# A change to a kernel

A Trainium2 kernel in raw Bass. Each change is traced through the code before it is run; then its result is given, and at the end why.

## The inputs

The reference program's inputs, by name, type and shape:

~~~text
x: float32 [16, 64, 256]
ctx_512: float32 [16, 64, 64]
L0_xattn_Wq: float32 [2048, 256]
L0_xattn_w_kc_q: float32 [16, 128, 192]
L0_xattn_w_kc_kv: float32 [16, 128, 64]
L0_xattn_W_qr: float32 [16, 192, 64]
L0_xattn_W_kr: float32 [16, 64, 64]
L0_xattn_Wo: float32 [256, 2048]
L0_ffn_router_w: float32 [16, 256]
L0_ffn_expert_bias: float32 [16]
L0_ffn_gate_proj: float32 [16, 256, 224]
L0_ffn_up_proj: float32 [16, 256, 224]
L0_ffn_down_proj: float32 [16, 224, 256]
~~~

## The kernel

This version passes the check below. Parts that the changes do not touch are left out, as marked.

~~~python
from contextlib import ExitStack
import numpy as np
import concourse.bass as bass
from concourse import mybir
F32 = mybir.dt.float32
F16 = mybir.dt.float16
I32 = mybir.dt.int32
U32 = mybir.dt.uint32
ALU = mybir.AluOpType
ACT = mybir.ActivationFunctionType
AX = mybir.AxisListType
P = 128
B, S, D = 16, 64, 256
L, DC = 64, 64
H, K, CQ, R = 16, 128, 192, 64
E, F, TOPK = 16, 224, 4
T = B * S // P
IC = D // P
FH = F // 2
# ... lines 20 to 34 stand in the diff
            return es.enter_context(nc.sbuf_tensor(name, shape, dt))
        def sem(name):
            return es.enter_context(nc.semaphore(name))
        X = sb("X", [P, T, D])
        XN = sb("XN", [P, T, D])
        XNT = sb("XNT", [P, IC, T * P])
        KVD = sb("KVD", [P, B, DC])
        CN = sb("CN", [P, C_END])
        IDN = CN[:, C_IDN:C_IDN + P]
        RC = CN[:, C_ROPE_C:C_ROPE_C + DC]
# ... lines 45 to 52 stand in the diff
        KVT = sb("KVT", [P, B, L])
        QREG = sb("QREG", [P, H * CQ])
        WQR = QREG[:, NP * CQ:].rearrange("p (q c) -> p q c", q=NP)
        WKR = sb("WKR", [P, NP, P])
        WORK = sb("WORK", [P, 2 * H * K])
        KCA = WORK[:, 0:H * K].rearrange("p (h k) -> p h k", h=H)
# ... lines 59 to 61 left out
        WQ = STAGE[:, 0:H * D].rearrange("p (h i) -> p h i", h=H)
        WO = STAGE[:, H * D:].rearrange("p (h i) -> p h i", h=H)
        WD = STAGE[0:FH, :].rearrange("p (e c i) -> p e c i", e=E, c=2)
        KCKV = sb("KCKV", [P, H, DC])
        CA = sb("CA", [P, H, DC])
        CB = sb("CB", [P, NP, 2, DC])
        EK = sb("EK", [P, H, DC])
        M = sb("M", [P, IC, H, DC])
        N = sb("N", [P, NP, D])
# ... lines 71 to 81 left out
        ST62 = sb("ST62", [P, 6])
        MV2 = sb("MV2", [P, 2])
# ... lines 84 to 91 stand in the diff
        LG = sb("LG", [P, E])
        M8 = sb("M8", [P, 8])
        I8 = sb("I8", [P, 8], U32)
        I4F = sb("I4F", [P, TOPK])
        D4 = sb("D4", [P, TOPK])
# ... lines 97 to 99 left out
        OH = sb("OH", [P, TOPK, E])
        OW = sb("OW", [P, TOPK, E])
        OR = sb("OR", [P, TOPK, E])
        MT = sb("MT", [P, E], F16)
        TRI = sb("TRI", [P, P], F16)
# ... lines 105 to 114 stand in the diff
        CUM = sb("CUM", [P, E, E])
        CI = sb("CI", [P, E])
# ... lines 117 to 133 stand in the diff
        ACT_T = CA[0:FH, :, :].rearrange("p h d -> p (h d)")[:, 0:4 * P].rearrange("p (b c n) -> p b c n", b=2, c=2)
        bank = [es.enter_context(nc.psum_tensor(f"bank{i}", [P, 512], F32)) for i in range(8)]
        ld = {n: sem(f"ld_{n}") for n in ("x0", "x1", "kv", "const", "qr0", "qr1", "kc0", "kc1", "wq0", "wq1", "wq2", "wq3",
                                          "kckv", "wo0", "wo1", "router", "wgu", "wd")}
        setup = sem("setup")
# ... lines 139 to 146 left out
        g_done, g_evac = sem("g_done"), sem("g_evac")
        s_done, max_done, exp_done = sem("s_done"), sem("max_done"), sem("exp_done")
        rcp_done, norm_done = sem("rcp_done"), sem("norm_done")
        pt_done, pt_evac = sem("pt_done"), sem("pt_evac")
        ctx_done, ctx_evac = sem("ctx_done"), sem("ctx_evac")
# ... lines 152 to 174 stand in the diff
            return 16 * (UN // 2 * q + j // 2 + 1)
        def no_tile(t):
# ... lines 177 to 182 stand in the diff
                skip_runtime_bounds_check_because="the table is made of minima with E - 1 and of a count of tiles")
            return list(e)
        def tiles_used(engine):
# ... lines 186 to 191 stand in the diff
            def part(dst, src, g, n):
                h = slice(n * g, n * g + n)
                return sp.dma_start(dst[:, h, :], src[:, h, :])
            for g in range(2):
                part(WQR, wqrp, g, 4).then_inc(ld[f"qr{g}"], 16)
# ... lines 197 to 199 left out
            for g in range(4):
                part(WQ, wq, g, 4).then_inc(ld[f"wq{g}"], 16)
            sp.dma_start(KCKV[:, :, :], kckv).then_inc(ld["kckv"], 16)
            for g in range(2):
                part(WO, woT, g, 8).then_inc(ld[f"wo{g}"], 16)
# ... lines 205 to 237 stand in the diff
                h = slice(T // 2 * u, T // 2 * (u + 1))
                gp.tensor_tensor(RSTD[:, h], VE[:, h], MH[:, :].to_broadcast([P, T // 2]), ALU.pow).then_inc(ln_rstd, 1)
            gp.wait_ge(ld["kv"], 16)
            gp.wait_ge(ld["const"], 16)
            hd = DC // 2
            for lo in (0, hd):
                src = hd - lo
                gp.tensor_tensor(KT1[:, :, lo:lo + hd], KVD[:, :, src:src + hd],
                                 RS[:, lo:lo + hd].unsqueeze(1).to_broadcast([P, B, hd]), ALU.mult).then_inc(ropa, 1)
            gp.wait_ge(ropc, 1)
            def rstd2(t):
                if no_tile(t):
                    return
# ... lines 251 to 317 stand in the diff
                return act.activation(dst, src, ACT.Copy)
            def part(dst, src, g, n):
# ... lines 320 to 354 left out
            def queries(t, g):
                if no_tile(t):
                    return
                act.wait_ge(g_done, 2 * t + g + 1)
                if positive(t):
                    act.wait_ge(s_done, 2 * t)
                evac(GQ[:, 4 * g:4 * g + 4, :], bank[g][:, :].rearrange("p (q n) -> p q n", q=4)).then_inc(g_evac, 1)
            def exp(t, b):
                if no_tile(t):
                    return
                act.wait_ge(max_done, 2 * t + b + 1)
                if positive(t):
                    act.wait_ge(pt_done, 2 * t + b - 1)
                for q in range(NP):
                    to = q if b == 0 else q ^ 1
                    act.activation(PR[:, b, to, :], bank[2 + b][:, q * L:(q + 1) * L], ACT.Exp, bias=NM[:, b, q:q + 1],
                                   accum_out=SM[:, b, to:to + 1]).then_inc(exp_done, 1)
# ... lines 372 to 378 left out
            def latent(t, b):
# ... lines 380 to 387 left out
                evac(to, bank[4 + b][:, :].rearrange("p (j r s) -> p j r s", j=NP // 2, r=2)).then_inc(ctx_evac, 1)
            def xt2(t):
                if no_tile(t):
                    return
# ... lines 392 to 398 stand in the diff
                act.wait_ge(rt, 6 * t + 2)
                act.activation(D4[:, :], D4[:, :], ACT.Exp, accum_out=S4[:, :]).then_inc(top_exp, 1)
# ... lines 401 to 410 stand in the diff
                latent(i, 1)
            queries(0, 0)
# ... lines 413 to 428 stand in the diff
                    return
                act.wait_ge(xg_done, g + 1)
                if positive(g - 1):
                    act.wait_ge(gu_done, g - 1)
                evac(XGT[:, j % 2, :, :], bank[j % 2][:, 0:IC * P].rearrange("p (c n) -> p c n", c=IC)).then_inc(xg_evac, 1)
# ... lines 434 to 449 left out
            def steps(q, ks):
                for k in ks:
                    rows_t(q, k + 1)
                    index(q, k + 1)
                    silu(q, k)
                    act_t(q, k - 1)
            index(0, 0)
# ... lines 457 to 470 stand in the diff
                dve.wait_ge(n_done, j + 1)
                dve.tensor_copy(N[:, 2 * j:2 * j + 2, :],
# ... lines 473 to 508 left out
            def norm(t, b):
                if no_tile(t):
                    return
                u = 2 * t + b
                dve.wait_ge(exp_done, NP * (u + 1))
                dve.reciprocal(RI[:, b, :], SM[:, b, :]).then_inc(rcp_done, 1)
                dve.wait_ge(rcp_done, u + 1)
                dve.tensor_tensor(PR[:, b, :, :], PR[:, b, :, :], RI[:, b, :].unsqueeze(2).to_broadcast([P, NP, L]),
                                  ALU.mult).then_inc(norm_done, 1)
# ... lines 518 to 520 left out
            def residual(t):
                if no_tile(t):
                    return
                dve.wait_ge(out_done, t + 1)
                xt = X[:, bass.ds(t, 1), :].rearrange("p a i -> p (a i)")
                dve.tensor_tensor(xt, bank[6][:, 0:D], xt, ALU.add).then_inc(x1_done, 1)
                wait_alone(x1_done, t + 1)
                dve.bn_stats(ST62[:, :], xt).then_inc(l2_stats, 1)
                wait_alone(l2_stats, t + 1)
                dve.bn_aggr(MV2[:, :], ST62[:, :]).then_inc(l2_aggr, 1)
                dve.wait_ge(l2_aggr, t + 1)
                dve.tensor_scalar(VE2[:, :], MV2[:, 1:2], EPS, None, ALU.add).then_inc(l2_eps, 1)
            def norm2(t):
# ... lines 534 to 550 stand in the diff
                dve.tensor_scalar(D4[:, :], M8[:, 0:TOPK], M8[:, 0:1], None, ALU.subtract).then_inc(rt, 1)
                dve.max_index(I8[:, :], M8[:, :], LG[:, :]).then_inc(rt, 1)
                dve.wait_ge(rt, r + 3)
                dve.tensor_copy(I4F[:, :], I8[:, 0:TOPK]).then_inc(rt, 1)
# ... lines 555 to 562 left out
            def weights_scale(t):
                r = 6 * t
                dve.wait_ge(top_exp, t + 1)
                dve.reciprocal(R4[:, :], S4[:, :]).then_inc(rt, 1)
                dve.wait_ge(rt, r + 6)
                dve.tensor_scalar(W4[:, :], D4[:, :], R4[:, :], None, ALU.mult).then_inc(xtra, 1)
            def weights_place(t):
                dve.wait_ge(xtra, 2 * t + 1)
                dve.tensor_tensor(OW[:, :, :], OH[:, :, :], W4[:, :].unsqueeze(2).to_broadcast([P, TOPK, E]),
# ... lines 572 to 580 stand in the diff
                weights_scale(t)
                weights_place(t)
                weights_sum(t)
# ... lines 584 to 676 stand in the diff
                    return
                dve.wait_ge(gathered[j % UN], nth_gather(q, j))
                if positive(g - UN + 1):
                    dve.wait_ge(scaled, g - UN + 1)
                dve.tensor_copy(WC[:, j % UN:j % UN + 1], XG[:, j % UN, bass.ds(D + e, 1)]).then_inc(wc_done, 1)
# ... lines 682 to 699 left out
            def steps(q, ks):
                e = experts(mybir.EngineType.DVE, UN * q + ks[0] + 1, len(ks))
                for k in ks:
                    weight(q, k + 1, e[k - ks[0]])
                    product(q, k)
                    weigh(q, k - BEHIND)
            weight(0, 0, experts(mybir.EngineType.DVE, 0, 1)[0])
            used = tiles_used(mybir.EngineType.DVE)
            def tail(q, k):
# ... lines 709 to 720 stand in the diff
                pe.wait_ge(ld[f"qr{g // 2}"], 32)
                for q in range(2 * g, 2 * g + 2):
# ... lines 723 to 726 left out
                    for u in HALVES:
                        last = pe.matmul(bank[g][u, o:o + DC], WQR[:, q, P:CQ], WKR[:, q, u], start=True, stop=True)
                last.then_inc(c_done, 1)
            def compressed(g):
                pe.wait_ge(ld[f"kc{g // 2}"], 32)
                pe.wait_ge(c_evac, 3 * g + 3)
                for q in range(2 * g, 2 * g + 2):
                    o = (q % 2) * P
                    for v in range(2):
# ... lines 736 to 738 left out
                        for u in HALVES:
                            last = pe.matmul(bank[4 + g][u, to], KCA[:, 2 * q + v, u], CA[:, 2 * q + v, :],
                                             start=False, stop=True)
                last.then_inc(ek_done, 1)
            def absorbed(g):
                pe.wait_ge(ld[f"wq{g}"], 16)
                pe.wait_ge(ek_evac, g + 1)
                for h in range(4 * g, 4 * g + 4):
                    for c in range(IC):
                        o = (4 * c + h % 4) * DC
                        for u in HALVES:
                            last = pe.matmul(bank[g][u, o:o + DC], WQ[:, h, c * P + u.start:c * P + u.stop], EK[:, h, :],
# ... lines 751 to 792 left out
            def query(t, g, q):
                if no_tile(t):
                    return
                if q == 0 and positive(t):
                    pe.wait_ge(g_evac, 2 * t + g - 1)
                h = 8 * g + 2 * q
                for c in range(IC):
                    last = pe.matmul(bank[g][:, q * P:(q + 1) * P], M[:, c, h:h + 2, :].rearrange("p h d -> p (h d)"),
                                     XNT[:, c, bass.ts(t, P)], start=(c == 0), stop=(c == IC - 1))
                if q == 3:
                    last.then_inc(g_done, 1)
# ... lines 804 to 819 left out
            def transposed(t, b):
# ... lines 821 to 823 left out
                for j in range(4):
                    last = pe.transpose(bank[2 + b][:, j * P:(j + 1) * P],
                                        PR[:, b, 2 * j:2 * j + 2, :].rearrange("p q l -> p (q l)"), IDN)
                last.then_inc(pt_done, 1)
            def attend(t):
                if no_tile(t):
                    return
# ... lines 831 to 839 stand in the diff
                        m = pe.matmul(bank[4 + b][to:to + 64, :],
                                      KR[lo:lo + 64, 2 * t + b, :],
                                      PT[lo:lo + 64, b, :], start=True, stop=True)
                m.then_inc(ctx_done, 2)
            def project(t, q):
                if no_tile(t):
                    return
                if q == 0:
# ... lines 848 to 884 stand in the diff
                route(i - 2)
# ... lines 886 to 908 stand in the diff
                for q in range(4):
                    query(0, g, q)
# ... lines 911 to 925 stand in the diff
                g = UN * q + j
                if outside(g):
                    return
                pe.wait_ge(gathered[j % UN], nth_gather(q, j))
                if positive(g - 1):
                    pe.wait_ge(xg_evac, g - 1)
                for c in range(IC):
                    last = pe.transpose(bank[j % 2][:, c * P:(c + 1) * P], XG[:, j % UN, c * P:(c + 1) * P], IDN)
                last.then_inc(xg_done, 1)
            def gate_up(q, j, e):
# ... lines 936 to 941 left out
                for c in range(IC):
                    last = pe.matmul(bank[2 + j % 2][:, 0:2 * F], XGT[:, j % 2, c, :],
# ... lines 944 to 946 left out
            def turn_act(q, j):
# ... lines 948 to 953 left out
                for c in range(2):
                    last = pe.transpose(bank[4 + j % 2][0:FH, c * P:(c + 1) * P], AC[:, j % 2, c * FH:(c + 1) * FH], IDN)
                last.then_inc(at_done, 1)
            def down(q, j, e):
# ... lines 958 to 963 left out
                for c in range(2):
                    last = pe.matmul(bank[6 + j % 2][:, 0:D], ACT_T[:, j % 2, c, :],
# ... lines 966 to 968 left out
            def steps(q, ks, skip=0):
                e = [None] * skip + experts(mybir.EngineType.PE, UN * q + ks[0] - BEHIND + skip, len(ks) + BEHIND - skip)
                for k in ks:
                    turn(q, k + 1)
                    gate_up(q, k, e[k - ks[0] + BEHIND])
                    turn_act(q, k - 1)
                    down(q, k - BEHIND, e[k - ks[0]])
            turn(0, 0)
            used = tiles_used(mybir.EngineType.PE)
            def tail(q, k):
                e = experts(mybir.EngineType.PE, UN * q + k - BEHIND, BEHIND)
                turn_act(q, k - 1)
# ... lines 981 to 987 stand in the diff
                    with pe.If(used == UN * q + k):
                        tail(q, k)
_OUT = ((B, S, D), "float32")
def kernel(**inputs):
# ... lines 992 to 1000 left out
    cos = np.repeat(np.cos(ang), 2, axis=-1).astype(np.float32)
    sin = np.repeat(np.sin(ang), 2, axis=-1).astype(np.float32)
    sin[:, :DC // 2] *= -1.0
    upto = np.tril(np.ones((E, E), np.float32))
# ... lines 1005 to 1012 stand in the diff
    wkrb = np.zeros((2, R, NP, 2, DC), np.float32)
    for v in range(2):
# ... lines 1015 to 1038 left out
~~~

## The check

Each version is built for the chip and then run in the instruction-level simulator with its race detector on. The run must end, and the outputs must be finite and agree with the reference within bounds. A version can fail by a data race, a semaphore race, a deadlock, NaN or inf, wrong values, a read of memory that it has not written, or a refusal by the build. The simulator fills memory that was never written with NaN and refuses most reads of bytes that still belong to an earlier tile.

## Change 1, to the kernel above

~~~diff
--- before.py
+++ after.py
@@ -20,15 +20,20 @@
 NP = H // 2
 EPS = 1e-5
 HALVES = (slice(0, 64), slice(64, 128))
-XR = D + E
+XR = D + E + 1
+CAP = B * S + P
+SPAN = CAP // P
+ROWS = E * CAP
 NT = (B * S * TOPK - E) // P + E
 UN = 4
-AHEAD = 3
 BEHIND = 2
+XB = 3
+SURE = B * S * TOPK // P // UN
+CH = 4
 NG = -(-(NT + 1) // UN)
 NOWHERE = 8192
 C_IDN, C_ROPE_C, C_ROPE_S, C_HALF, C_IOTA, C_STEP, C_UPTO, C_G, C_TRI, C_END = (
-    int(v) for v in np.cumsum([0, P, DC, DC, 2, P, T, E * E, 1, P]))
+    int(v) for v in np.cumsum([0, P, DC, DC, 2, E, E * T, E * E, 1, P]))
 def build(nc, x, ctxd, const, wqrp, wkrb, kcqT_a, kcqp_b, wq, kckv, woT, rwT, bias, wgu, wd, out):
     with ExitStack() as es:
         def sb(name, shape, dt=F32):
@@ -45,8 +50,7 @@
         RS = CN[:, C_ROPE_S:C_ROPE_S + DC]
         HALF = CN[:, C_HALF:C_HALF + 2]
         IOTA = CN[:, C_IOTA:C_IOTA + E]
-        IOTAP = CN[:, C_IOTA:C_IOTA + P]
-        STEP = CN[:, C_STEP:C_STEP + T]
+        STEP = CN[:, C_STEP:C_STEP + E * T].rearrange("p (e t) -> p e t", e=E)
         UPTO = CN[:, C_UPTO:C_UPTO + E * E].rearrange("p (e f) -> p e f", e=E)
         GCOL = CN[:, C_G:C_G + 1]
         KR = sb("KR", [P, B, DC])
@@ -84,8 +88,8 @@
         VE2 = sb("VE2", [P, 1])
         RSTD2 = sb("RSTD2", [P, 1])
         MH = sb("MH", [P, 1])
-        XE = sb("XE", [P, XR])
-        XN2 = XE[:, 0:D]
+        XE = sb("XE", [P, XB, XR])
+        PADR = sb("PADR", [P, XR])
         XN2C = sb("XN2C", [P, IC, P])
         RW = sb("RW", [P, IC, E])
         BI = sb("BI", [P, E])
@@ -105,10 +109,7 @@
         ONES = sb("ONES", [P, P], F16)
         RUN = sb("RUN", [P, E])
         RK = sb("RK", [P, E])
-        RK4 = sb("RK4", [P, TOPK])
-        PLACE = sb("PLACE", [P, T, TOPK], U32)
-        TOK = sb("TOK", [P, T])
-        EMPTY = sb("EMPTY", [P, P])
+        PLACE = sb("PLACE", [P, XB, TOPK], I32)
         CMP = sb("CMP", [P, E, T])
         TE = sb("TE", [P, E])
         TR = sb("TR", [P, E])
@@ -117,17 +118,16 @@
         FL = sb("FL", [P, 2, E])
         EG = sb("EG", [P, 4])
         TAB = sb("TAB", [1, P], I32)
-        INVT = WORK[:, 0:P]
-        OHC = WORK[:, P:2 * P]
-        OHCT = WORK[:, 2 * P:3 * P]
-        INVZ = sb("INVZ", [P, NT])
-        SLOT = sb("SLOT", [P, NG * UN + AHEAD + BEHIND, 2], U32)
-        IDX = sb("IDX", [P, UN, 2], U32)
+        TABR = sb("TABR", [1, P], I32)
+        CNT = sb("CNT", [1, E], I32)
+        IDX = sb("IDX", [P, UN], U32)
         XG = XN[:, 0:5, :].rearrange("p t i -> p (t i)")[:, 0:UN * XR].rearrange("p (u i) -> p u i", u=UN)
         XGT = XN[:, 5:7, :].rearrange("p t (c n) -> p t c n", c=IC)
         YW = WORK[:, 0:UN * D].rearrange("p (u i) -> p u i", u=UN)
         WC = sb("WC", [P, UN])
         ZERO = sb("ZERO", [P, D])
+        SUMA = M[:, :, :, :].rearrange("p c h d -> p (c h d)").rearrange("p (c i) -> p c i", c=CH)
+        SUMB = N[:, :, :].rearrange("p q i -> p (q i)").rearrange("p (c i) -> p c i", c=CH)
         WGU = sb("WGU", [P, E, IC, 2 * F])
         SG = WORK[:, 3072:3072 + 2 * F].rearrange("p (b f) -> p b f", b=2)
         AC = WORK[:, 3584:3584 + 2 * F].rearrange("p (b f) -> p b f", b=2)
@@ -152,23 +152,24 @@
         out_done, x1_done = sem("out_done"), sem("x1_done")
         l2_stats, l2_aggr, l2_eps, l2_rstd, l2_done = (sem(n) for n in ("l2_stats", "l2_aggr", "l2_eps", "l2_rstd", "l2_done"))
         xt2_done, xt2_evac = sem("xt2_done"), sem("xt2_evac")
-        place_done, place_sent, rk_read = sem("place_done"), sem("place_sent"), sem("rk_read")
-        emptied, slots_loaded = sem("emptied"), sem("slots_loaded")
+        rk_read, place_done, tok_done = sem("rk_read"), sem("place_done"), sem("tok_done")
+        sent = [sem(f"sent{k}") for k in range(XB)]
+        cnt_done, padded, spare = sem("cnt_done"), sem("padded"), sem("spare_tile")
+        acc_done, part_in = [sem("even_done"), sem("odd_done")], [[sem(f"part{a}{c}") for c in range(CH)] for a in range(2)]
+        summed = sem("summed")
         lg_done, lg_read, rt = sem("lg_done"), sem("lg_read"), sem("router_step")
         top_exp, xtra, wt_done = sem("top_exp"), sem("weights_step"), sem("weights_done")
         casts, mt_done, rk_done, rk = sem("casts"), sem("mt_done"), sem("rk_done"), sem("rank_step")
         tb, tab_done, tab_ready = sem("table_step"), sem("tab_done"), sem("tab_ready")
-        slots_ready, row_stored, weight_stored = sem("slots_ready"), sem("row_stored"), sem("weight_stored")
         x1_stored, zeroed = sem("x1_stored"), sem("zeroed")
         idx_ready, gathered = sem("idx_ready"), [sem(f"gathered{k}") for k in range(UN)]
         xg_done, xg_evac = sem("xg_done"), sem("xg_evac")
         scaled, added, merged = sem("scaled"), [sem("added_even"), sem("added_odd")], sem("merged")
         gu_done, silu_done, act_done = sem("gu_done"), sem("silu_done"), sem("act_done")
         at_done, at_evac = sem("at_done"), sem("at_evac")
-        y_done, wc_done, spread = sem("y_done"), sem("wc_done"), sem("spread_step")
-        rows = nc.dram_tensor("rows", (B * S, XR), F32, kind="Internal").ap()
+        y_done, wc_done = sem("y_done"), sem("wc_done")
+        rows = nc.dram_tensor("rows", (ROWS + P, XR), F32, kind="Internal").ap()
         odd = nc.dram_tensor("odd", (B * S, D), F32, kind="Internal").ap()
-        slots = nc.dram_tensor("slots", (E * T * P, 1), F32, kind="Internal").ap()
         def nth_gather(q, j):
             return 16 * (q + j // UN + 1)
         def nth_add(q, j):
@@ -177,6 +178,21 @@
             return isinstance(t, int) and not 0 <= t < T
         def outside(g):
             return isinstance(g, int) and g < 0
+        def row_tiles(engine, g, n):
+            _, e = nc.values_load_multi_w_load_instructions(
+                TABR[0:1, bass.ds(g, n)], engines=(engine,), min_val=0, max_val=ROWS // P,
+                skip_runtime_bounds_check_because="the table is made of minima with the number of tiles of rows")
+            return list(e)
+        def ends(engine, e, n):
+            _, r = nc.values_load_multi_w_load_instructions(
+                CNT[0:1, e:e + n], engines=(engine,), min_val=0, max_val=ROWS - P,
+                skip_runtime_bounds_check_because="an expert has at most as many rows as there are tokens")
+            return list(r)
+        def pad(engine, first, n):
+            engine.wait_ge(cnt_done, 1)
+            engine.wait_ge(setup, 4)
+            for r in ends(engine.engine, first, n):
+                engine.dma_start(rows[bass.ds(r, P), :], PADR[:, :]).then_inc(padded, 16)
         def experts(engine, g, n, least=0, most=E - 1):
             _, e = nc.values_load_multi_w_load_instructions(
                 TAB[0:1, bass.ds(g, n)], engines=(engine,), min_val=least, max_val=most,
@@ -186,6 +202,8 @@
             return experts(engine, P - 1, 1, B * S * TOPK // P, NT)[0]
         def positive(n):
             return not isinstance(n, int) or n > 0
+        def chunk(acc, c):
+            return acc.rearrange("(p t) i -> p (t i)", p=P).rearrange("p (c i) -> p c i", c=CH)[:, c, :]
         block = es.enter_context(nc.Block())
         @block.sync
         def _(sp):
@@ -205,33 +223,57 @@
             sp.dma_start(RW[:, :, :], rwT).then_inc(ld["router"], 16)
             sp.dma_start(BI[:, :], bias).then_inc(ld["router"], 16)
             sp.dma_start(WGU[:, :, :, :], wgu).then_inc(ld["wgu"], 16)
-            sp.wait_ge(casts, 1)
-            sp.dma_start(slots.rearrange("(c s) a -> c (s a)", s=P), EMPTY[:, :]).then_inc(emptied, 16)
             sp.wait_ge(m_done, 4)
             sp.wait_ge(n_done, 4)
             sp.dma_start(WD, wd).then_inc(ld["wd"], 16)
             sp.wait_ge(setup, 2)
             sp.dma_start(odd.rearrange("(t p) i -> p t i", p=P), ZERO[:, :].unsqueeze(1).to_broadcast([P, T, D])).then_inc(zeroed, 16)
-            def store(t):
-                if not no_tile(t):
-                    sp.wait_ge(x1_done, t + 1)
-                    sp.dma_start(out[bass.ts(t, P), :], X[:, bass.ds(t, 1), :].rearrange("p a i -> p (a i)")).then_inc(x1_stored, 16)
-                    sp.wait_ge(l2_done, t + 1)
-                    sp.dma_start(rows[bass.ts(t, P), 0:D], XE[:, 0:D]).then_inc(row_stored, 16)
-                if not no_tile(t - 1):
-                    sp.wait_ge(wt_done, t)
-                    sp.dma_start(rows[bass.ts(t - 1, P), D:XR], XE[:, D:XR]).then_inc(weight_stored, 16)
-            store(0)
-            with sp.Fori(1, T) as t:
-                store(t)
-            store(T)
-            sp.wait_ge(place_sent, 16 * TOPK * T)
-            sp.dma_start(INVT, slots.rearrange("(c s) a -> c (s a)", s=P)).then_inc(slots_loaded, 16)
+            sp.wait_ge(setup, 4)
+            sp.dma_start(rows[ROWS:ROWS + P, :], PADR[:, :]).then_inc(spare, 16)
+            for t in range(T):
+                sp.wait_ge(x1_done, t + 1)
+                sp.dma_start(out[t * P:(t + 1) * P, :], X[:, t, :]).then_inc(x1_stored, 16)
+            pad(sp, 0, E // 2)
+            for k in range(XB):
+                sp.wait_ge(sent[k], 16 * TOPK * len(range(k, T, XB)))
+            sp.wait_ge(padded, 16 * E)
+            sp.wait_ge(spare, 16)
+            sp.wait_ge(tab_ready, 3)
+            used = tiles_used(mybir.EngineType.SP)
+            tiles = rows.rearrange("(a p) i -> a p i", p=P)
+            def load(q, j, tile):
+                g = UN * q + j
+                k = j % UN
+                if positive(g - UN + 1):
+                    sp.wait_ge(xg_done, g - UN + 1)
+                    sp.wait_ge(wc_done, g - UN + 1)
+                    sp.wait_ge(idx_ready, g - UN + 1)
+                sp.dma_start(XG[:, k, :], tiles[bass.ds(tile, 1), :, :].rearrange("a p i -> (a p) i")).then_inc(gathered[k], 16)
+            def steps(q, ks):
+                for k, tile in zip(ks, row_tiles(mybir.EngineType.SP, UN * q + ks[0] + 1, len(ks))):
+                    load(q, k + 1, tile)
+            load(0, 0, row_tiles(mybir.EngineType.SP, 0, 1)[0])
+            steps(0, range(UN))
+            with sp.Fori(1, SURE) as q:
+                steps(q, range(UN))
+            with sp.Fori(SURE, NG) as q:
+                for k in range(UN):
+                    with sp.If(used > UN * q + k):
+                        steps(q, (k,))
+            sp.wait_ge(acc_done[1], 1)
+            for c in range(CH):
+                sp.dma_start(SUMB[:, c, :], chunk(odd, c)).then_inc(part_in[1][c], 16)
+            for c in range(0, CH, 2):
+                sp.wait_ge(summed, c + 1)
+                sp.dma_start(chunk(out, c), SUMA[:, c, :]).then_inc(merged, 16)
+            sp.wait_ge(merged, 16 * CH)
         @block.gpsimd
         def _(gp):
             gp.memset(ZERO[:, :], 0.0).then_inc(setup, 1)
             gp.memset(MH[:, :], -0.5).then_inc(setup, 1)
             gp.memset(CB[:, :, :, :], 0.0).then_inc(cb_zero, 1)
+            gp.memset(PADR[:, 0:D + E], 0.0).then_inc(setup, 1)
+            gp.memset(PADR[:, D + E:XR], float(NOWHERE)).then_inc(setup, 1)
             gp.wait_ge(setup, 2)
             for u in range(2):
                 gp.wait_ge(ln_eps, u + 1)
@@ -251,67 +293,53 @@
                 gp.wait_ge(l2_eps, t + 1)
                 gp.tensor_tensor(RSTD2[:, :], VE2[:, :], MH[:, :], ALU.pow).then_inc(l2_rstd, 1)
             def place(t):
-                gp.wait_ge(emptied, 16)
+                if no_tile(t):
+                    return
+                gp.wait_ge(l2_done, t + 1)
+                gp.wait_ge(wt_done, t + 1)
                 gp.wait_ge(place_done, t + 1)
                 for k in range(TOPK):
-                    gp.indirect_dma_start(out=slots, out_offset=bass.IndirectOffsetOnAxis(ap=PLACE[:, t, k:k + 1], axis=0),
-                                          in_=TOK[:, t:t + 1], in_offset=None).then_inc(place_sent, 16)
-            for t in range(T):
+                    gp.indirect_dma_start(out=rows, out_offset=bass.IndirectOffsetOnAxis(ap=PLACE[:, t % XB, k:k + 1], axis=0),
+                                          in_=XE[:, t % XB, :], in_offset=None).then_inc(sent[t % XB], 16)
+            for t in range(T + 1):
                 rstd2(t)
-                if t >= 2:
-                    place(t - 2)
-            place(T - 2)
-            place(T - 1)
-            gp.wait_ge(row_stored, 16 * T)
-            gp.wait_ge(weight_stored, 16 * T)
+                place(t - 1)
             gp.wait_ge(x1_stored, 16 * T)
             gp.wait_ge(zeroed, 16)
-            gp.wait_ge(tab_ready, 2)
+            gp.wait_ge(tab_ready, 3)
             used = tiles_used(mybir.EngineType.Pool)
-            gp.wait_ge(slots_ready, 1)
             def met(*waits):
                 waits = [(s, n if isinstance(n, int) else gp.to_reg(n)) for s, n in waits if positive(n)]
                 gp.wait_ge(zeroed, 16)
                 for s, n in waits:
                     gp.wait_ge(s, n)
-            def gather(q, j, rows_of):
-                k = j % UN
+            def add(q, j):
                 g = UN * q + j
                 if outside(g):
                     return
-                met((xg_done, g - UN + 1), (wc_done, g - UN + 1), (idx_ready, g - AHEAD + 1))
-                gp.indirect_dma_start(out=XG[:, k, :], out_offset=None, in_=rows,
-                                      in_offset=bass.IndirectOffsetOnAxis(ap=rows_of, axis=0)).then_inc(gathered[k], 16)
-            def add(q, j, rows_of):
-                g = UN * q + j
-                if outside(g):
-                    return
-                met((scaled, g + 1), (added[j % 2], nth_add(q, j - 2)))
+                met((scaled, g + 1), (idx_ready, g + 1), (added[j % 2], nth_add(q, j - 2)))
                 gp.indirect_dma_start(out=out if j % 2 == 0 else odd,
-                                      out_offset=bass.IndirectOffsetOnAxis(ap=rows_of, axis=0),
+                                      out_offset=bass.IndirectOffsetOnAxis(ap=IDX[:, j % UN:j % UN + 1], axis=0),
                                       in_=YW[:, j % UN, :], in_offset=None, bounds_check=B * S - 1, oob_is_err=False,
                                       compute_op=ALU.add).then_inc(added[j % 2], 16)
-            for j in range(AHEAD):
-                gather(0, j, SLOT[:, j, 0:1])
             def steps(q, ks):
                 for k in ks:
-                    gather(q, k + AHEAD, IDX[:, k, 0:1])
-                    add(q, k - BEHIND, IDX[:, k, 1:2])
+                    add(q, k - BEHIND)
             def tail(q, k):
                 for j in (k, k + 1):
-                    met((idx_ready, UN * q + j + 1))
-                    add(q, j - BEHIND, IDX[:, j % UN, 1:2])
-                met(*((added[j % 2], nth_add(q, j - BEHIND)) for j in (k, k + 1)))
-                gp.dma_start(out.rearrange("(p t) i -> p (t i)", p=P), odd.rearrange("(p t) i -> p (t i)", p=P),
-                             accum_op=ALU.add, max_dma_last_dim=8 * D * 4).then_inc(merged, 16)
+                    add(q, j - BEHIND)
+                for j in (k, k + 1):
+                    met((added[j % 2], nth_add(q, j - BEHIND)))
+                    gp.sem_inc(acc_done[j % 2], 1)
             steps(0, range(UN))
-            with gp.Fori(1, NG) as q:
+            with gp.Fori(1, SURE) as q:
+                steps(q, range(UN))
+            with gp.Fori(SURE, NG) as q:
                 for k in range(UN):
                     with gp.If(used > UN * q + k):
                         steps(q, (k,))
                     with gp.If(used == UN * q + k):
                         tail(q, k)
-            gp.wait_ge(merged, 16)
         @block.scalar
         def _(act):
             def evac(dst, src):
@@ -392,7 +420,7 @@
                 act.wait_ge(xt2_done, t + 1)
                 if positive(t):
                     act.wait_ge(lg_done, t)
-                evac(XN2C[:, :, :], bank[4][:, 0:D].rearrange("p (c n) -> p c n", c=IC)).then_inc(xt2_evac, 1)
+                evac(XN2C[:, :, :], bank[7][:, 0:D].rearrange("p (c n) -> p c n", c=IC)).then_inc(xt2_evac, 1)
             def top(t):
                 if no_tile(t):
                     return
@@ -401,10 +429,10 @@
             def step(i):
                 xt2(i - 2)
                 exp(i, 0)
+                exp(i, 1)
                 top(i - 2)
-                exp(i, 1)
+                queries(i + 1, 0)
                 pt(i, 0)
-                queries(i + 1, 0)
                 pt(i, 1)
                 queries(i + 1, 1)
                 latent(i, 0)
@@ -413,16 +441,16 @@
             queries(0, 1)
             for i in range(T + 2):
                 step(i)
-            act.wait_ge(tab_ready, 2)
+            pad(act, E // 2, E // 2)
+            act.wait_ge(tab_ready, 3)
             used = tiles_used(mybir.EngineType.Activation)
-            act.wait_ge(slots_ready, 2)
-            def index(q, k):
-                g = UN * q + k
-                n = nth_add(q, k - UN - BEHIND)
+            def index(q, j):
+                g = UN * q + j
+                act.wait_ge(gathered[j % UN], nth_gather(q, j))
+                n = nth_add(q, j - UN)
                 if positive(n):
-                    act.wait_ge(added[k % 2], n)
-                act.activation(IDX[:, k % UN, :], SLOT[:, bass.ds(g + AHEAD, 1), :].rearrange("p a i -> p (a i)"),
-                               ACT.Copy).then_inc(idx_ready, 1)
+                    act.wait_ge(added[j % 2], n)
+                act.activation(IDX[:, j % UN:j % UN + 1], XG[:, j % UN, D + E:XR], ACT.Copy).then_inc(idx_ready, 1)
             def rows_t(q, j):
                 g = UN * q + j
                 if outside(g):
@@ -457,14 +485,21 @@
             rows_t(0, 0)
             def tail(q, k):
                 act_t(q, k - 1)
-                index(q, k + 1)
             steps(0, range(UN))
-            with act.Fori(1, NG) as q:
+            with act.Fori(1, SURE) as q:
+                steps(q, range(UN))
+            with act.Fori(SURE, NG) as q:
                 for k in range(UN):
                     with act.If(used > UN * q + k):
                         steps(q, (k,))
                     with act.If(used == UN * q + k):
                         tail(q, k)
+            act.wait_ge(acc_done[0], 1)
+            for c in range(CH):
+                act.dma_start(SUMA[:, c, :], chunk(out, c)).then_inc(part_in[0][c], 16)
+            for c in range(1, CH, 2):
+                act.wait_ge(summed, c + 1)
+                act.dma_start(chunk(out, c), SUMA[:, c, :]).then_inc(merged, 16)
         @block.vector
         def _(dve):
             def output_weights(j):
@@ -534,17 +569,20 @@
                 if no_tile(t):
                     return
                 dve.wait_ge(l2_rstd, t + 1)
-                if positive(t):
-                    dve.wait_ge(xt2_done, t)
-                    dve.wait_ge(row_stored, 16 * t)
-                xt = X[:, bass.ds(t, 1), :].rearrange("p a i -> p (a i)")
-                dve.tensor_scalar(XN2[:, :], xt, MV2[:, 0:1], RSTD2[:, :], ALU.subtract, ALU.mult).then_inc(l2_done, 1)
+                k = t % XB
+                if t >= XB:
+                    dve.wait_ge(xt2_done, t - XB + 1)
+                    dve.wait_ge(sent[k], 16 * TOPK * (t // XB))
+                    dve.tensor_scalar(XE[:, k, D + E:XR], XE[:, k, D + E:XR], float(XB * P), None, ALU.add).then_inc(tok_done, 1)
+                dve.tensor_scalar(XE[:, k, 0:D], X[:, t, :], MV2[:, 0:1], RSTD2[:, :], ALU.subtract, ALU.mult).then_inc(l2_done, 1)
             def router(t):
                 if no_tile(t):
                     return
                 r = 6 * t
                 dve.wait_ge(lg_done, t + 1)
-                dve.tensor_tensor(LG[:, :], bank[4][:, D:D + E], BI[:, :], ALU.add).then_inc(lg_read, 1)
+                if not positive(t):
+                    dve.wait_ge(ld["router"], 32)
+                dve.tensor_tensor(LG[:, :], bank[7][:, D:D + E], BI[:, :], ALU.add).then_inc(lg_read, 1)
                 wait_alone(lg_read, t + 1)
                 dve.max(M8[:, :], LG[:, :]).then_inc(rt, 1)
                 dve.wait_ge(rt, r + 1)
@@ -572,9 +610,7 @@
                                   ALU.mult).then_inc(xtra, 1)
             def weights_sum(t):
                 dve.wait_ge(xtra, 2 * t + 2)
-                if positive(t):
-                    dve.wait_ge(weight_stored, 16 * t)
-                dve.tensor_reduce(XE[:, D:XR], OW[:, :, :].rearrange("p k e -> p e k"), AX.X, ALU.add).then_inc(wt_done, 1)
+                dve.tensor_reduce(XE[:, t % XB, D:D + E], OW[:, :, :].rearrange("p k e -> p e k"), AX.X, ALU.add).then_inc(wt_done, 1)
             def weights(t):
                 if no_tile(t):
                     return
@@ -584,93 +620,71 @@
             def tally(t):
                 if no_tile(t):
                     return
-                r = 4 * t
                 if positive(t):
-                    dve.wait_ge(rk, r)
+                    dve.wait_ge(rk, 2 * t)
                 dve.wait_ge(rk_done, t + 1)
-                dve.tensor_tensor(RK[:, :], bank[5][:, 0:E], RUN[:, :], ALU.add).then_inc(rk, 1)
-                dve.wait_ge(rk, r + 1)
-                dve.tensor_tensor(RUN[:, :], bank[5][:, E:2 * E], RUN[:, :], ALU.add).then_inc(rk_read, 1)
-            def rank(t):
-                if no_tile(t):
-                    return
-                r = 4 * t
+                dve.tensor_tensor(RK[:, :], bank[6][:, D + P:D + P + E], RUN[:, :], ALU.add).then_inc(rk, 1)
+                dve.wait_ge(rk, 2 * t + 1)
+                dve.tensor_tensor(RUN[:, :], bank[6][:, D + P + E:D + P + 2 * E], RUN[:, :], ALU.add).then_inc(rk_read, 1)
                 dve.tensor_tensor(OR[:, :, :], OH[:, :, :], RK[:, :].unsqueeze(1).to_broadcast([P, TOPK, E]),
                                   ALU.mult).then_inc(rk, 1)
-                dve.wait_ge(rk, r + 2)
-                dve.tensor_reduce(RK4[:, :], OR[:, :, :], AX.X, ALU.add).then_inc(rk, 1)
-                dve.wait_ge(rk, r + 3)
-                dve.scalar_tensor_tensor(PLACE[:, t, :], I4F[:, :], float(T * P), RK4[:, :], ALU.mult,
-                                         ALU.add).then_inc(place_done, 1)
-                dve.sem_inc(rk, 1)
+                dve.wait_ge(rk, 2 * t + 2)
+                if t >= XB:
+                    dve.wait_ge(sent[t % XB], 16 * TOPK * (t // XB))
+                with nc.allow_low_precision(reason="a sum of one whole number and of zeros is exact"):
+                    dve.tensor_reduce(PLACE[:, t % XB, :], OR[:, :, :], AX.X, ALU.add).then_inc(place_done, 1)
             def step(i, first=False):
-                rank(i - 3)
                 maximum(i, 0)
                 maximum(i, 1)
                 if first:
                     for j in range(4):
                         output_weights(j)
+                residual(i - 1)
+                norm(i, 0)
                 router(i - 2)
-                norm(i, 0)
-                residual(i - 1)
                 norm(i, 1)
                 norm2(i - 1)
                 weights(i - 2)
                 tally(i - 2)
-            dve.memset(EMPTY[:, :], 0.0).then_inc(casts, 1)
             dve.tensor_copy(TRI[:, :], CN[:, C_TRI:C_TRI + P]).then_inc(casts, 1)
             dve.memset(ONES[:, :], 1.0).then_inc(casts, 1)
-            dve.memset(RUN[:, :], 0.0).then_inc(casts, 1)
-            dve.memset(SLOT[:, :, 0], 0).then_inc(casts, 1)
-            dve.memset(SLOT[:, :, 1], NOWHERE).then_inc(casts, 1)
-            dve.tensor_scalar(TOK[:, :], STEP, GCOL, 1.0, ALU.add, ALU.add).then_inc(casts, 1)
-            dve.wait_ge(casts, 7)
-            dve.wait_ge(ld["router"], 32)
+            dve.tensor_copy(RUN[:, :], STEP[:, :, 0]).then_inc(casts, 1)
+            for k in range(XB):
+                dve.tensor_scalar(XE[:, k, D + E:XR], GCOL, float(k * P), None, ALU.add).then_inc(casts, 1)
+            dve.wait_ge(casts, 3 + XB)
             for i in range(T):
                 step(i, first=(i == 0))
-            rank(T - 3)
             router(T - 2)
             weights(T - 2)
             residual(T - 1)
             tally(T - 2)
             norm2(T - 1)
-            rank(T - 2)
             router(T - 1)
+            weights(T - 1)
             tally(T - 1)
-            rank(T - 1)
             dve.wait_ge(rk_read, T)
-            dve.tensor_tensor(CMP[:, :, :], RUN[:, :].unsqueeze(2).to_broadcast([P, E, T]),
-                              STEP.unsqueeze(1).to_broadcast([P, E, T]), ALU.is_gt).then_inc(tb, 1)
+            dve.tensor_copy(CNT[:, :], RUN[0:1, :]).then_inc(cnt_done, 1)
+            dve.tensor_tensor(CMP[:, :, :], RUN[:, :].unsqueeze(2).to_broadcast([P, E, T]), STEP, ALU.is_gt).then_inc(tb, 1)
             dve.wait_ge(tb, 1)
             dve.tensor_reduce(TE[:, :], CMP[:, :, :], AX.X, ALU.add).then_inc(tb, 1)
             dve.wait_ge(tb, 2)
             dve.tensor_tensor(CUM[:, :, :], TE[:, :].unsqueeze(1).to_broadcast([P, E, E]), UPTO, ALU.mult).then_inc(tb, 1)
-            dve.tensor_scalar(TR[:, :], TE[:, :], -1.0, float(T), ALU.mult, ALU.add).then_inc(tb, 1)
+            dve.tensor_scalar(TR[:, :], TE[:, :], -1.0, float(SPAN), ALU.mult, ALU.add).then_inc(tb, 1)
             dve.wait_ge(tb, 4)
             dve.tensor_reduce(CI[:, :], CUM[:, :, :], AX.X, ALU.add).then_inc(tb, 1)
             dve.wait_ge(tb, 5)
             dve.scalar_tensor_tensor(FL[:, 1, :], CI[:, :], GCOL, TR[:, :], ALU.is_le, ALU.mult).then_inc(tb, 1)
             dve.tensor_scalar(FL[:, 0, :], CI[:, :], GCOL, None, ALU.is_le).then_inc(tb, 1)
-            weights_scale(T - 1)
+            dve.tensor_copy(TAB[:, P - 1:P], CI[0:1, E - 1:E]).then_inc(tab_ready, 1)
             dve.wait_ge(tb, 7)
             dve.tensor_reduce(EG[:, 0:2], FL[:, :, :], AX.X, ALU.add).then_inc(tb, 1)
-            weights_place(T - 1)
             dve.wait_ge(tb, 8)
-            dve.tensor_scalar(EG[:, 3:4], EG[:, 1:2], GCOL, float(P), ALU.add, ALU.min).then_inc(tb, 1)
+            dve.tensor_scalar(EG[:, 3:4], EG[:, 1:2], GCOL, float(ROWS // P), ALU.add, ALU.min).then_inc(tb, 1)
             dve.tensor_scalar(EG[:, 2:3], EG[:, 0:1], float(E - 1), None, ALU.min).then_inc(tb, 1)
-            weights_sum(T - 1)
-            dve.wait_ge(tb, 10)
-            dve.tensor_scalar(OHC[:, :], IOTAP, EG[:, 3:4], None, ALU.is_equal).then_inc(spread, 1)
             dve.wait_ge(tab_done, 1)
-            dve.tensor_copy(OHCT[:, :], bank[6][:, P:2 * P]).then_inc(spread, 1)
-            dve.tensor_copy(TAB[:, 0:P - 1], bank[6][0:1, 0:P - 1]).then_inc(tab_ready, 1)
-            dve.tensor_copy(TAB[:, P - 1:P], CI[0:1, E - 1:E]).then_inc(tab_ready, 1)
-            dve.wait_ge(tab_done, 2)
-            dve.tensor_scalar(SLOT[:, 0:NT, 0], bank[5][:, 0:NT], -1.0, 0.0, ALU.add, ALU.max).then_inc(slots_ready, 1)
-            dve.tensor_scalar(INVZ[:, :], bank[5][:, 0:NT], 0.0, float(NOWHERE), ALU.is_equal, ALU.mult).then_inc(tb, 1)
-            dve.wait_ge(tb, 11)
-            dve.scalar_tensor_tensor(SLOT[:, AHEAD + BEHIND:AHEAD + BEHIND + NT, 1], bank[5][:, 0:NT], -1.0, INVZ[:, :],
-                                     ALU.add, ALU.add).then_inc(slots_ready, 1)
+            dve.tensor_copy(TABR[:, :], bank[4][0:1, P:2 * P]).then_inc(tab_ready, 1)
+            dve.tensor_copy(TAB[:, 0:P - 1], bank[4][0:1, 0:P - 1]).then_inc(tab_ready, 1)
+            dve.wait_ge(tab_ready, 3)
             def weight(q, j, e):
                 g = UN * q + j
                 if outside(g):
@@ -709,12 +723,18 @@
                 weigh(q, k - 2)
                 weigh(q, k - 1)
             steps(0, range(UN))
-            with dve.Fori(1, NG) as q:
+            with dve.Fori(1, SURE) as q:
+                steps(q, range(UN))
+            with dve.Fori(SURE, NG) as q:
                 for k in range(UN):
                     with dve.If(used > UN * q + k):
                         steps(q, (k,))
                     with dve.If(used == UN * q + k):
                         tail(q, k)
+            for c in range(CH):
+                for a in range(2):
+                    dve.wait_ge(part_in[a][c], 16)
+                dve.tensor_tensor(SUMA[:, c, :], SUMA[:, c, :], SUMB[:, c, :], ALU.add).then_inc(summed, 1)
         @block.tensor
         def _(pe):
             def rotated(g):
@@ -831,9 +851,6 @@
                 pe.wait_ge(pt_evac, 2 * t + 2)
                 if positive(t):
                     pe.wait_ge(ctx_evac, 2 * t)
-                if positive(t - 1):
-                    pe.wait_ge(lg_read, t - 1)
-                    pe.wait_ge(rk_read, t - 1)
                 for b in range(2):
                     for lo in (0, 64):
                         to = lo if b == 0 else 64 - lo
@@ -848,37 +865,37 @@
                     pe.wait_ge(ctx_evac, 2 * t + 2)
                     if positive(t):
                         pe.wait_ge(x1_done, t)
+                    if positive(t - 1):
+                        pe.wait_ge(rk_read, t - 1)
                 m = pe.matmul(bank[6][:, 0:D], CT[:, q, :], N[:, q, :], start=(q == 0), stop=(q == NP - 1))
                 if q == NP - 1:
                     m.then_inc(out_done, 1)
-            def latents(t, b):
-                return 2 * min(t, T - 1) + b + 1 if isinstance(t, int) else 2 * t + b + 1
             def route(t):
                 if no_tile(t):
                     return
                 pe.wait_ge(l2_done, t + 1)
-                pe.wait_ge(ctx_evac, latents(t + 1, 0))
                 if positive(t):
                     pe.wait_ge(lg_read, t)
                 for c in range(IC):
-                    last = pe.transpose(bank[4][:, c * P:(c + 1) * P], XN2[:, c * P:(c + 1) * P], IDN)
+                    last = pe.transpose(bank[7][:, c * P:(c + 1) * P], XE[:, t % XB, c * P:(c + 1) * P], IDN)
                 last.then_inc(xt2_done, 1)
             def logits(t):
                 if no_tile(t):
                     return
                 pe.wait_ge(xt2_evac, t + 1)
+                if not positive(t):
+                    pe.wait_ge(ld["router"], 32)
                 for c in range(IC):
-                    last = pe.matmul(bank[4][:, D:D + E], XN2C[:, c, :], RW[:, c, :], start=(c == 0), stop=(c == IC - 1))
+                    last = pe.matmul(bank[7][:, D:D + E], XN2C[:, c, :], RW[:, c, :], start=(c == 0), stop=(c == IC - 1))
                 last.then_inc(lg_done, 1)
             def ranks(t):
                 if no_tile(t):
                     return
                 pe.wait_ge(mt_done, t + 1)
-                pe.wait_ge(ctx_evac, latents(t + 1, 1))
                 if positive(t):
                     pe.wait_ge(rk_read, t)
-                pe.matmul(bank[5][:, 0:E], TRI[:, :], MT[:, :], start=True, stop=True)
-                pe.matmul(bank[5][:, E:2 * E], ONES[:, :], MT[:, :], start=True, stop=True).then_inc(rk_done, 1)
+                pe.matmul(bank[6][:, D + P:D + P + E], TRI[:, :], MT[:, :], start=True, stop=True)
+                pe.matmul(bank[6][:, D + P + E:D + P + 2 * E], ONES[:, :], MT[:, :], start=True, stop=True).then_inc(rk_done, 1)
             def step(i, first=False):
                 for q in range(NP):
                     score(i, q)
@@ -886,23 +903,29 @@
                 if first:
                     for j in range(4):
                         output_weights(j)
-                for q in range(NP // 2):
-                    project(i - 1, q)
-                logits(i - 2)
-                for q in range(NP // 2, NP):
-                    project(i - 1, q)
-                ranks(i - 2)
+                if i < T:
+                    for q in range(NP // 2):
+                        project(i - 1, q)
+                    logits(i - 2)
+                    for q in range(NP // 2, NP):
+                        project(i - 1, q)
+                else:
+                    logits(i - 2)
+                    for q in range(NP):
+                        project(i - 1, q)
+                for q in range(4):
+                    query(i + 1, 0, q)
                 transposed(i, 0)
                 for q in range(4):
-                    query(i + 1, 0, q)
+                    query(i + 1, 1, q)
                 transposed(i, 1)
-                for q in range(4):
-                    query(i + 1, 1, q)
+                if not no_tile(i - 1):
+                    pe.wait_ge(x1_done, i)
+                ranks(i - 2)
                 if first:
                     pe.wait_ge(n_evac, 4)
                 attend(i)
             pe.wait_ge(setup, 2)
-            pe.wait_ge(ld["router"], 32)
             for g in range(2):
                 pe.wait_ge(m_evac, 2 * g + 2)
                 pe.wait_ge(xt_evac, 1)
@@ -911,15 +934,11 @@
             for i in range(T + 2):
                 step(i, first=(i == 0))
             pe.wait_ge(tb, 10)
-            pe.matmul(bank[6][0:1, 0:P], EG[:, 2:3], IDN, start=True, stop=True)
-            pe.wait_ge(spread, 1)
-            pe.transpose(bank[6][:, P:2 * P], OHC[:, :], IDN).then_inc(tab_done, 1)
-            pe.wait_ge(spread, 2)
-            pe.wait_ge(slots_loaded, 16)
-            pe.matmul(bank[5][:, 0:NT], INVT[:, :], OHCT[:, 0:NT], start=True, stop=True).then_inc(tab_done, 1)
+            pe.matmul(bank[4][0:1, 0:P], EG[:, 2:3], IDN, start=True, stop=True)
+            pe.matmul(bank[4][0:1, P:2 * P], EG[:, 3:4], IDN, start=True, stop=True).then_inc(tab_done, 1)
             for _ in range(5):
                 pe.matmul(bank[7][:, 0:D], ZERO[:, 0:P], ZERO[:, :], start=True, stop=True)
-            pe.wait_ge(tab_ready, 2)
+            pe.wait_ge(tab_ready, 3)
             pe.wait_ge(ld["wgu"], 16)
             pe.wait_ge(ld["wd"], 16)
             def turn(q, j):
@@ -981,7 +1000,9 @@
                 down(q, k - 2, e[0])
                 down(q, k - 1, e[1])
             steps(0, range(UN), skip=BEHIND)
-            with pe.Fori(1, NG) as q:
+            with pe.Fori(1, SURE) as q:
+                steps(q, range(UN))
+            with pe.Fori(SURE, NG) as q:
                 for k in range(UN):
                     with pe.If(used > UN * q + k):
                         steps(q, (k,))
@@ -1005,8 +1026,8 @@
     ahead = np.triu(np.ones((P, P), np.float32), 1)
     const = np.concatenate([np.eye(P, dtype=np.float32), np.concatenate([cos, cos]), np.concatenate([sin, sin]),
                             np.repeat(np.eye(2, dtype=np.float32), P // 2, axis=0),
-                            np.tile(np.arange(P, dtype=np.float32), (P, 1)),
-                            np.tile(np.arange(T, dtype=np.float32) * P, (P, 1)),
+                            np.tile(np.arange(E, dtype=np.float32), (P, 1)),
+                            np.tile((np.arange(E)[:, None] * CAP + np.arange(T) * P).astype(np.float32).reshape(1, E * T), (P, 1)),
                             np.tile(upto.reshape(1, E * E), (P, 1)),
                             np.arange(P, dtype=np.float32).reshape(P, 1), ahead], axis=1)
     kvd = a["ctx_512"].transpose(1, 0, 2)
~~~

### Trace

1. Hunks, in order.
- Constants: XR 273, CAP 1152, SPAN 9, ROWS 18432, XB 3, SURE 8, CH 4; the CN columns become E and E*T wide.
- Buffers: STEP is [P,E,T]; XE has 3 slots; PADR, TABR, CNT are new; PLACE is I32 with 3 slots; IDX is [P,4]; SUMA aliases M, SUMB aliases N. SLOT, TOK, EMPTY and INV* go.
- Semaphores: sent[3], padded, spare, cnt_done, acc_done, part_in, summed, tok_done. DRAM `rows` becomes (18560, 273).
- SP: x1 stores, pads, tile loads, half of the final sum's DMAs. Pool: scatters whole rows, keeps the adds.
- ACT: reordered step, index read from XG, pads, final DMAs. DVE: reordered step, tally, tables, final add.
- PE: router in bank 7, ranks in bank 6 columns 384..416, tables in bank 4. Loops split at SURE.

2. Constants. C_END sums 128, 64, 64, 2, 16, 128, 256, 1, 128, and the host concatenation has the same order and widths. NT = 4080//128 + 16 = 47, NG = 12, SURE = 8. XG needs 4*273 = 1092 of the 1280 elements of XN tiles 0..4, so XGT in tiles 5..6 is untouched. M and N hold 2048 elements per partition each, which is CH*512.

3. Row addresses. RUN starts as `STEP[:, :, 0]` = 1152e. After all tokens it is 1152e + count, at most 17280 + 1024 = 18304 = ROWS - P, so `max_val` holds. A pad covers 128 rows from there, ending at most at 1152e + 1152, inside the expert's region. Can a loaded tile hold a row nobody wrote? ceil(count/128)*128 is at most count + 127, so the pad covers it. An empty expert has no tile.

4. Tile table. TR = 9 - TE. For a tile g of expert e, the sum over earlier experts plus g is 9e + (g - earlier tiles), the right 128-row tile. For g >= total it is 144 - total + g, clamped to 144, the spare tile. `rows` has 145 tiles, and the spare is written from PADR and waited for by `sp.wait_ge(spare, 16)`. tb counts: CMP 1, TE 2, CUM and TR 4, CI 5, FL 7, EG 8, then 10, which PE awaits. tab_ready has three increments and every consumer waits for 3.

5. PADR. Pool increments setup to 3 and 4 with the two PADR memsets; SP and `pad` wait for 4. Is the older wait for 2 still met by ZERO and MH? They come first on the same queue, so 2 is reached after them; the Trainium skill gives that queue as strict FIFO. Pad rows carry zero weights and index 8192, above `bounds_check` 1023, so their adds are skipped.

6. XE slots. Initially casts are 1 + 1 + 1 + 3 = 6 = 3 + XB. Token column at t=0 is p, at t=3 it is p + 384, at t=6 p + 768: right. norm2(3) waits xt2_done 1 and sent[0] 64, the four scatters of tile 0. Could a scatter of tile 3 fill that count? place(3) waits l2_done 4, incremented after this wait. norm2(7) uses slot 1 and waits 128, tiles 1 and 4. The weights of a tile are written a step after its norm2, so that wait also covers them. Does the scatter see the token column, with tok_done awaited by none? place waits place_done, reached after many later DVE instructions that waited on their predecessors, so the update is long complete.

7. Pool cycle? norm2(t) is in DVE step t+1 and needs rstd2(t), behind place(t-2), which needs tally(t-2) in DVE step t. For t=3 the sent wait needs place(0), issued before rstd2(2). No cycle. Scatter rows are unique per DMA because expert and rank together are distinct.

8. tally. rk has two increments a tile, waits 2t, 2t+1, 2t+2. RUN of tile t-1 reaches tally(t) through `pe.wait_ge(rk_read, t)` before rk_done. PLACE slot reuse waits the same sent value. The reduce into I32 sits in `nc.allow_low_precision`, and the values, at most 18303, are exact.

9. Bank 6. project(t) waits x1_done t and rk_read t-1: at PE step 3, project(2) waits rk_read 1, the tally of tile 0, the only earlier ranks. ranks(i-2) comes after all eight project matmuls and after x1_done i, so residual's read is over and no open accumulation loses its bits. Step 8: project(7) waits rk_read 6, tally(5), which ran in DVE step 7. Step 9: x1 is all done, no new wait needed. The Trainium skill's bank-collision rule is met by these semaphores.

10. Bank 7. route(t) waits lg_read t, ACT waits xt2_done, logits waits xt2_evac, DVE waits lg_done: a closed chain. The later dummy matmuls follow tb 10, after router(7). Bank 4 at the tables: project(7) waited ctx_evac 16. Removed ld waits reappear in logits(0) and router(0).

11. Deadlock in the reordered step i. PE: project(i-1) around logits(i-2), query(i+1,0), transposed(i,0), query(i+1,1), transposed(i,1), x1 wait, ranks, attend. ACT: xt2, exp 0, exp 1, top, queries(i+1,0), pt, pt, queries. DVE: maxima, residual(i-1), norm 0, router, norm 1, norm2, weights, tally. residual needs project, whose logits needs xt2, first on ACT. exp(i,1) needs pt_done 2i, from step i-1. top needs router, which needs norm(i,0) and exp(i,0), earlier on ACT. queries(i+1,0) needs query, placed ahead of transposed(i,0). transposed(i,1) needs norm 1, after router, whose logits is already issued. Tail: DVE does residual(7) before tally(6), and PE's ranks(6) waits x1_done 8. No cycle.

12. Expert loop. load of g=4 waits xg_done, wc_done and idx_ready at 1, the readers of slot 0. Each gathered[k] has one load in flight. index(0,4) on ACT in trip 3 waits added[0] 16, add(0,0), needing scaled 1 from DVE trip 2, which needs silu(0,2) and act_t(0,0), both earlier on ACT. Pool's add in trip 2 is not behind anything of trip 3. Middle, g=20: added[0] >= 16*(16//2+1) = 144, add of 16. Last: used is 32..47; the sure loop ends at trip 31, and `used == UN*q+k` is met at latest at q=11, k=3. IDX for the last two tiles was made earlier, so tail needs no index.

13. rows ordering. SP waits sent (192, 192, 128), padded 256 and spare before any load; each is a complete total, as the skill's shared-semaphore warning demands. Pads may overlap place(7) in time, but address disjoint rows by step 3.

14. Final sum. Pool waits the last add of each parity, then increments acc_done. SP reads `odd` into SUMB, ACT reads `out` into SUMA, DVE waits both parts per chunk, and each out chunk is written after summed c+1, hence after its own read. Chunks are disjoint columns. M and N had their last reads in query(7) and project(7). merged reaches 64, awaited by SP.

15. Growth: XE about 2.2 KB, PADR 1.1 KB, TABR 0.5 KB, against about 1.5 KB removed; the total cannot be formed.

16. Weighing. No fault stands. The riskiest new access is the SP tile load of `rows`, which three queues wrote; the total waits on sent, padded and spare close it. Next is bank 6 sharing, closed by x1_done and rk_read. Residual risk lies in builder checks on the dynamic loads and in omitted lines. The forecast is a pass.

Verdict before the run: it passes the check (chance of passing: 77 in 100).

### Result

The version passed the check. It also gave the right result on a Trainium2 chip.

## Why change 1 passed

A near version read memory that it had not written, or went out of bounds:

~~~text
RuntimeError: Attempt to read data for sbuf tensor TAB (id: 64) accessed memory that's uninitialized
~~~

From that version to this one:

~~~diff
--- before.py
+++ after.py
@@ -685,4 +685,5 @@
             dve.tensor_copy(TABR[:, :], bank[4][0:1, P:2 * P]).then_inc(tab_ready, 1)
             dve.tensor_copy(TAB[:, 0:P - 1], bank[4][0:1, 0:P - 1]).then_inc(tab_ready, 1)
+            dve.wait_ge(tab_ready, 3)
             def weight(q, j, e):
                 g = UN * q + j
~~~

The easiest break is on DVE, which both writes and reads the expert table. `dve.tensor_copy(TAB[:, 0:P - 1], bank[4][0:1, 0:P - 1])` runs on the engine's datapath, while `weight(0, 0, experts(mybir.EngineType.DVE, 0, 1)[0])` loads a register from `TAB`. The Trainium skill separates the two: the sequencer waits only for earlier engine instructions to be dispatched, so program order does not finish the copy.

`dve.wait_ge(tab_ready, 3)` does. The `TAB[:, P - 1:P]`, `TABR` and `TAB[:, 0:P - 1]` copies raise it by one each, and 3 needs all of them.

The near version lacks only this line, and its message reports an uninitialized read of `TAB`. It does not name the pair; likely it is the load of entry 0 ahead of the last copy. The last entry was copied before the later `tb` and `tab_done` waits.

The old kernel had no such line but was protected: after both `TAB` copies, DVE issued the `INVZ` instruction and stood at `dve.wait_ge(tb, 11)`, which that instruction raises. The change deletes that block, so the new wait must replace it. SP, ACT, Pool and PE have their own waits for 3.

The trace in hindsight. The forecast was right. Step 4 touched the deciding line with "every consumer waits for 3", which is true, but it never set out that DVE reads its own table, nor that the deleted `tb` 11 wait had covered this before; step 16 named other risks as the greatest. Step 15 is false in "about 1.5 KB removed": `EMPTY` 512, `SLOT` 424, `INVZ` 188, `PLACE` 80, `TOK` 32, `RK4` 16 and `IDX` 16 make 1268 bytes per partition. The result settles its open doubts over space and the builder's checks on dynamic loads. In step 12, the claim on `silu(0,2)` and `act_t(0,0)` rested partly on left-out lines.

To carry over. When a change deletes instructions after an engine fills a table that the same engine loads into registers, check that a semaphore wait for the filling copies still precedes the first load.
